# A change to a kernel

A Trainium2 kernel in raw Bass. Each change is traced through the code before it is run; then its result is given, and at the end why.

## The inputs

The reference program's inputs, by name, type and shape:

~~~text
L0_attn_a_hidden_states: float32 [2, 2048, 256]
L0_attn_a_Wq: float32 [256, 256]
L0_attn_a_Wk: float32 [256, 256]
L0_attn_a_Wv: float32 [256, 256]
L0_attn_a_Wc: float32 [256, 256]
L0_attn_a_terrace_mix: float32 [64]
L0_attn_a_index_decays: float32 [16, 64]
L0_attn_a_mega_decays: float32 [16]
L0_attn_b_w_gate: float32 [256, 4]
L0_attn_b_w_q: float32 [256, 128]
L0_attn_b_w_k: float32 [4, 256, 128]
L0_attn_b_w_v: float32 [4, 256, 256]
L0_attn_b_w_gk1: float32 [4, 256, 16]
L0_attn_b_w_gk2: float32 [4, 16, 128]
L0_attn_b_b_gk: float32 [4, 128]
L0_attn_b_w_ks: float32 [256, 128]
L0_attn_b_w_vs: float32 [256, 256]
L0_attn_b_w_gk1s: float32 [256, 16]
L0_attn_b_w_gk2s: float32 [16, 128]
L0_attn_b_b_gks: float32 [128]
L0_attn_b_w_g: float32 [256, 256]
L0_attn_b_w_o: float32 [256, 256]
L0_attn_b_norm_w: float32 [64]
L0_ffn_gate_w: float32 [16, 256]
L0_ffn_w_gate: float32 [16, 256, 128]
L0_ffn_w_up: float32 [16, 256, 128]
L0_ffn_w_down: float32 [16, 128, 256]
L0_ffn_ws_gate: float32 [256, 128]
L0_ffn_ws_up: float32 [256, 128]
L0_ffn_ws_down: float32 [128, 256]
~~~

## The kernel

This version passes the check below. Parts that the changes do not touch are left out, as marked.

~~~python
import numpy as np
import concourse.bass as bass
from concourse import mybir
from contextlib import ExitStack
F32 = mybir.dt.float32
BF16 = mybir.dt.bfloat16
U32 = mybir.dt.uint32
ALU = mybir.AluOpType
ACT = mybir.ActivationFunctionType
AX = mybir.AxisListType
ds = bass.ds
P = 128
B, L, D = 2, 2048, 256
T = B * L
KC = D // P
NT = L // P
LN_EPS = 1e-5
H, DH, SEG = 16, 16, 64
R = L // SEG
HH = H // 2
NOISE_EPS = 1e-5
MASKED = 1.0e30
CW = 512
EV = DH + 1
SCALE = float(DH) ** -0.5
Q_PARTS = ((0, 3), (0, 2), (0, 1))
K_REPS = (3, 2, 1)
SLOTS = 6
class Mem:
# ... lines 30 to 33 left out
    def sb(self, name, shape, dt=F32):
        return self.ctx.enter_context(self.nc.sbuf_tensor(self.tag + name, shape, dt))
    def ps(self, name, shape, dt=F32):
        return self.ctx.enter_context(self.nc.psum_tensor(self.tag + name, shape, dt))
# ... lines 38 to 48 left out
def make_identity(pool, ident, made):
    pool.memset(ident[:, :], 0.0).then_inc(made, 1)
# ... lines 51 to 53 left out
def phase_project(nc, x, wq, wk, wv, q_parts, k_parts, q_full, k_tok, v_tok, terrace_mix, index_decays, mega_decays,
                  tw, eid, decay, stream, sq, sk, kh, vh, vs,
                  ident, identb, mask):
    with ExitStack() as ctx:
        m = Mem(nc, ctx, "pj_")
        G = 4
        W = G * P
# ... lines 61 to 63 left out
        TW = SEG + P
# ... lines 65 to 74 left out
        part = m.sb("part", [P, 2, 4, 3, W], BF16)
# ... lines 76 to 97 left out
        def _(sp):
# ... lines 99 to 108 left out
            for u in range(2):
                sp.dma_start(tmix[u * SEG:(u + 1) * SEG, :], terrace_mix).then_inc(cin, 16)
                sp.dma_start(dec[u * SEG:(u + 1) * SEG, :], index_decays).then_inc(cin, 16)
            sp.dma_start(lam_raw[:, :], mega_decays.to_broadcast([R, H])).then_inc(cin, 16)
            for n in range(NS):
                b, st, u = n // NSB, n % NSB, n % 2
                if n == NSB + 1:
# ... lines 116 to 119 left out
                    for lo, hi in Q_PARTS:
                        for p in range(lo, hi):
                            sp.dma_start(sq[slot * DH:(slot + 1) * DH, 0, :], q_parts[p, 0:DH, :]).then_inc(head_in, 16)
                            slot += 1
                if n == NSB + 2:
                    slot = 0
                    for p, reps in enumerate(K_REPS):
                        for _ in range(reps):
                            sp.dma_start(sk[slot * DH:(slot + 1) * DH, 0, :], k_parts[p, 0:DH, :]).then_inc(head_in, 16)
# ... lines 129 to 131 left out
                    sp.dma_start(vs[0:SEG, 0, EV:NT * EV], v_tok[0, SEG:P, 0:(NT - 1) * EV]).then_inc(head_in, 16)
                    sp.dma_start(vs[SEG:P, 0, :], v_tok[0, 0:SEG, :]).then_inc(head_in, 16)
                for i, j in enumerate(ORDER):
# ... lines 135 to 142 left out
                    sp.dma_start(dst[:, b * D + half:b * D + half + P, st * W:(st + 1) * W].rearrange("s p t -> p s t"),
                                 part[:, u, j, :, :]).then_inc(stored[b][u], 16)
# ... lines 145 to 153 left out
            for j in range(1, P // R):
                sp.dma_start(decay[j * R:(j + 1) * R, :, :], decay[0:R, :, :]).then_inc(spread, 16)
            sp.wait_ge(spread, 16 * (P // R - 1))
# ... lines 157 to 162 left out
        def _(pool):
            pool.memset(eps[:, :], LN_EPS).then_inc(made, 1)
            pool.memset(ident[:, :], 0.0).then_inc(made, 1)
# ... lines 166 to 169 left out
            pool.iota(gap_i[:, :], pattern=[[1, R]], base=-1, channel_multiplier=-1).then_inc(cmade, 1)
# ... lines 171 to 175 left out
            pool.memset(mask32[SEG:P, 0:SEG], MASKED).then_inc(made, 1)
            pool.wait_ge(made, 6)
            pool.tensor_copy(identb[:, :], ident[:, :]).then_inc(made, 1)
# ... lines 179 to 183 left out
            pool.memset(mask[:, 1, 0:SEG], MASKED).then_inc(made, 1)
# ... lines 185 to 187 left out
            for n in range(NS):
                u = n % 2
                for j in range(2):
                    pool.wait_ge(s_c0, 4 * n + j + 3)
                    pool.tensor_tensor(rest[:, u, j, :], full[:, u, j, :], part[:, u, j, 0, :], ALU.subtract).then_inc(g_r, 1)
                for j in range(2):
                    pool.wait_ge(s_c1, 4 * n + j + 3)
                    pool.tensor_tensor(part[:, u, j, 2, :], rest[:, u, j, :], part[:, u, j, 1, :], ALU.subtract).then_inc(g_p2, 1)
            pool.wait_ge(g_p2, 2 * NS)
            pool.wait_ge(cdone, 3 + H)
            pool.affine_select(out=decay[0:R, :, :], in_=decay[0:R, :, :], compare_op=ALU.is_gt, fill=0.0, base=0,
                               pattern=[[0, H], [1, R]], channel_multiplier=-1).then_inc(cut, 1)
        @block.vector
        def _(dve):
# ... lines 202 to 221 left out
            for n in range(NS):
# ... lines 223 to 225 left out
                for i, j in ((0, 2), (1, 3)):
                    dve.wait_ge(s_full, 4 * n + i + 1)
                    nc.vector.tensor_copy(part[:, u, j, 0, :], full[:, u, j, :]).then_inc(s_c0, 1)
# ... lines 229 to 232 left out
                for i, j in ((0, 2), (1, 3)):
                    dve.wait_ge(s_r, 2 * n + i + 1)
                    nc.vector.tensor_copy(part[:, u, j, 1, :], rest[:, u, j, :]).then_inc(s_c1, 1)
                for i, j in ((2, 0), (3, 1)):
                    dve.wait_ge(s_full, 4 * n + i + 1)
                    nc.vector.tensor_copy(part[:, u, j, 0, :], full[:, u, j, :]).then_inc(s_c0, 1)
# ... lines 239 to 244 left out
                for i, j in ((2, 0), (3, 1)):
                    dve.wait_ge(g_r, 2 * n + j + 1)
                    nc.vector.tensor_copy(part[:, u, j, 1, :], rest[:, u, j, :]).then_inc(s_c1, 1)
# ... lines 248 to 255 left out
        def _(act):
            act.wait_ge(made, 1)
            def deviation(n):
                act.wait_ge(s_var, (n + 1) * G)
                nc.scalar.activation(std[:, n, :], mv[:, n, :, 1], ACT.Sqrt, bias=eps[:, 0:1]).then_inc(s_std, 1)
            def normalise(n):
# ... lines 262 to 264 left out
                for t in range(G):
                    ins = nc.scalar.activation(hn[:, t, :], x_s[:, n, t, :], ACT.Identity, bias=nbias[:, n, t:t + 1],
                                               scale=rstd[:, n, t:t + 1])
                ins.then_inc(s_hn, 1)
            def keep_turned(n):
                for k in range(KC):
# ... lines 271 to 273 left out
                    nc.scalar.copy(hT[:, n % 2, k, :], p_T[k][:, :]).then_inc(s_hT, 1)
            def keep_full(n, i):
# ... lines 276 to 280 left out
                nc.scalar.activation(full[:, n % 2, j, :], p_qk[(4 * n + i) % 3][:, :], ACT.Copy,
                                     scale=-SCALE if j < 2 else 1.0).then_inc(s_full, 1)
            def keep_v(n, i):
# ... lines 284 to 287 left out
                nc.scalar.copy(vv[:, b, :, :].rearrange("p h (t e) -> p t h e", e=EV)[:, t0:t0 + 2, :, 0:DH],
                               p_v[:, :, :].rearrange("p t (h e) -> p t h e", h=H)).then_inc(s_vv, 1)
            def keep_k(n, i):
                b, t0 = n // NSB, n % NSB * G + 2 * i
                act.wait_ge(s_kT, 2 * n + i + 1)
                nc.scalar.copy(kk[:, b, :, :].rearrange("p h (t e) -> p t h e", e=DH)[:, t0:t0 + 2, :, :],
                               p_k[i][:, :, :].rearrange("p t (h e) -> p t h e", h=H)).then_inc(s_kk, 1)
# ... lines 295 to 316 left out
            for u in range(2):
                nc.scalar.activation(eid[u * SEG:(u + 1) * SEG, :, u], dec[u * SEG:(u + 1) * SEG, :],
                                     ACT.Exp).then_inc(cdone, 1)
            act.wait_ge(s_lam, 2)
            for h in range(H):
                nc.scalar.activation(decay[0:R, h, :], gap[:, :], ACT.Exp, scale=lam[:, h:h + 1]).then_inc(cdone, 1)
        @block.tensor
        def _(pe):
            pe.wait_ge(made, 3)
            def turn(n):
# ... lines 327 to 329 left out
                for k in range(KC):
                    for t in range(G):
                        ins = nc.tensor.transpose(p_T[k][:, t * P:(t + 1) * P], hn[:, t, k * P:(k + 1) * P], ident[:, :])
# ... lines 333 to 341 left out
            def values(n, i):
                if n or i:
                    pe.wait_ge(s_vv, 2 * n + i)
                for t in range(2):
                    at = (2 * i + t) * P
                    for k in range(KC):
                        ins = nc.tensor.matmul(p_v[:, t, :], hT[:, n % 2, k, at:at + P], wv_s[:, k, :], start=(k == 0),
                                               stop=(k == KC - 1))
                ins.then_inc(s_v, 1)
            def turn_keys(n, i):
# ... lines 352 to 354 left out
                for t in range(2):
                    at = (2 * i + t) * P
                    for half in range(2):
                        ins = nc.tensor.transpose(p_k[i][:, t, half * P:(half + 1) * P],
                                                  full[:, n % 2, 2 + half, at:at + P], ident[:, :])
# ... lines 360 to 362 left out
            for n in range(NS):
# ... lines 364 to 366 left out
                values(n, 0)
                if n + 1 < NS:
                    turn(n + 1)
                values(n, 1)
                turn_keys(n, 0)
                turn_keys(n, 1)
CH = 1024
NQ = 4
KK = 3
QUADS = [(i, 7 - i, 8 + i, NT - 1 - i) for i in range(NQ)]
MISSING = 3.0e38
def phase_attend(nc, q_parts, k_parts, k_tok, v_tok, tw, eid, decay, sq, sk, kh, vh, vs, ident, identb, mask, Y, kv_dram, x, q_full, wc, kvc,
                 q0, x0, wc_s, own, state, keep):
# ... lines 380 to 386 stand in the diff
        NB = CH // P
        NS_B = 3
# ... lines 389 to 395 stand in the diff
            return g // NQ * UH + first[g % NQ] + k
        def unit_end(g):
            return unit(g, 0) + 1 + len(units[g % NQ])
        e_at = [P * t * (t - 1) // 2 for t in range(NT)]
        kvo = m.sb("kvo", [P, NT, KVW])
        E = m.sb("E", [P, P * NT * (NT - 1) // 2 + 4 * P])
        Tt = m.sb("Tt", [P, NQ, NQ, TW])
        TTs = m.sb("TTs", [P, 2, NQ * P])
        mn, rs = m.sb("mn", [P, NQ, NQ, KK]), m.sb("rs", [P, NQ, NQ, KK])
        top, diff = m.sb("top", [P, 2, NQ]), m.sb("diff", [P, 2, NQ, KK])
        f, fr = m.sb("f", [P, NQ, NQ, KK]), m.sb("fr", [P, NQ, KK])
        half = m.sb("half", [P, NQ, P // 2])
        tot, inv = m.sb("tot", [P, 2, NQ]), m.sb("inv", [P, 2, NQ])
        tot2, fi = m.sb("tot2", [P, NQ]), m.sb("fi", [P, NQ, KK])
# ... lines 410 to 416 stand in the diff
        M = m.ps("M", [P, CW])
        s_ready = m.sem("ready")
        qk_in = [m.sem(f"qk_in{u}") for u in range(2)]
        kv_in = [m.sem(f"kv_in{u}") for u in range(2)]
        QK_LOADS, KV_LOADS = 16 * 2 * SLOTS, 16 * 4
        s_S, s_mn, s_E = m.sem("S_written"), m.sem("minima"), m.sem("E_done")
        s_top, s_diff, s_f = m.sem("top"), m.sem("diff"), m.sem("f")
        s_half = m.sem("half_sums")
        s_ds, s_w, s_c2 = m.sem("diag_sums"), m.sem("weights"), m.sem("c2")
        s_tot, s_inv = m.sem("tot"), m.sem("inv")
        s_TT, s_TTs, s_O, s_invt, s_Y = m.sem("TT"), m.sem("TTs"), m.sem("OT"), m.sem("inv_t"), m.sem("Y")
        s_P, s_pc, s_pT, s_pTs = m.sem("pcs_mm"), m.sem("pcs_copy"), m.sem("pcsT_mm"), m.sem("pcsT_copy")
        s_kvo, s_KV, s_kvr, s_K2 = m.sem("kvo"), m.sem("KV"), m.sem("kvr"), m.sem("K2")
        s_own, kvc_in, s_keep = m.sem("own"), m.sem("kvc_in"), m.sem("keep")
        s_den, s_kvn, ahead = m.sem("den"), m.sem("kvn"), m.sem("ahead")
# ... lines 432 to 434 left out
        def _(sp):
            def load_qk(n):
                u, slot = n % 2, 0
                for lo, hi in Q_PARTS:
                    for part in range(lo, hi):
                        sp.dma_start(sq[slot * DH:(slot + 1) * DH, u, :],
                                     q_parts[part, n * DH:(n + 1) * DH, :]).then_inc(qk_in[u], 16)
                        slot += 1
                slot = 0
                for part, reps in enumerate(K_REPS):
                    for _ in range(reps):
                        sp.dma_start(sk[slot * DH:(slot + 1) * DH, u, :],
                                     k_parts[part, n * DH:(n + 1) * DH, :]).then_inc(qk_in[u], 16)
                        slot += 1
            def load_kv(n):
# ... lines 450 to 452 left out
                sp.dma_start(vs[0:SEG, u, EV:NT * EV], v_tok[n, SEG:P, 0:(NT - 1) * EV]).then_inc(kv_in[u], 16)
                sp.dma_start(vs[SEG:P, u, :], v_tok[n, 0:SEG, :]).then_inc(kv_in[u], 16)
            load_qk(1)
            load_kv(1)
            for n in range(NHEAD):
                if n + 2 < NHEAD:
# ... lines 459 to 461 left out
                    sp.wait_ge(s_kvo, n + 1)
                    load_kv(n + 2)
                sp.wait_ge(s_kvn, n + 1)
                sp.dma_start(kv_dram[n, :, :, :].rearrange("d r e -> r d e"),
                             kvn[:, n % 2, :].rearrange("r (d e) -> r d e", d=DH)).then_inc(kv_out[n % 2], 16)
                if n == H + 1:
                    for u in range(2):
                        sp.wait_ge(kv_out[u], 16 * (n // 2 + 1))
                    sp.dma_start(kvc[:, :, :, :], kv_dram[0:H, :, :, :].rearrange("(j h) d r e -> (h d) j r e", j=KC)
                                 ).then_inc(kvc_in, 16)
                    sp.dma_start(q0[:, :, :], q_full[:, 0:4 * P].rearrange("(k p) t -> p k t", k=KC)).then_inc(ahead, 16)
                    sp.dma_start(x0[:, :, :], rows(x, 0, 4)).then_inc(ahead, 16)
                    sp.dma_start(wc_s[:, :, :], wc).then_inc(ahead, 16)
            sp.wait_ge(ahead, 48)
            for u in range(2):
                sp.wait_ge(kv_out[u], 16 * (NHEAD // 2))
# ... lines 478 to 485 stand in the diff
            def differences(g):
                pool.wait_ge(s_top, g + 1)
                pool.tensor_tensor(diff[:, g % 2, :, :], mn[:, g % NQ, :, :],
                                   top[:, g % 2, :].unsqueeze(2).to_broadcast([P, NQ, KK]), ALU.subtract
                                   ).then_inc(s_diff, 1)
            def weights(g):
                q = g % NQ
                pool.wait_ge(s_f, g + 1)
                pool.wait_ge(s_ds, g + 1)
                pool.tensor_tensor(fr[:, :, :], f[:, q, :, :], rs[:, q, :, :], ALU.mult).then_inc(s_w, 1)
# ... lines 496 to 500 left out
                pool.tensor_tensor(fi[:, :, :], f[:, q, :, :], inv[:, g % 2, :].unsqueeze(2).to_broadcast([P, NQ, KK]),
# ... lines 502 to 505 left out
                h = g // NQ % H
                pool.tensor_tensor(c2[:, g % 2, :, :, PAD:PAD + 2],
                                   fi[:, :, :].unsqueeze(3).to_broadcast([P, NQ, KK, 2]),
                                   eid[:, h, :].unsqueeze(1).unsqueeze(1).to_broadcast([P, NQ, KK, 2]),
                                   ALU.mult).then_inc(s_c2, 1)
            def diag_sums(g):
                pool.wait_ge(s_E, unit(g, 0) + 1)
                w = P // 2
                pool.tensor_tensor(half[:, :, 0:w], Tt[:, g % NQ, :, SEG:SEG + w], Tt[:, g % NQ, :, SEG + w:TW], ALU.add
# ... lines 515 to 521 left out
                pool.wait_ge(s_half, step)
                pool.tensor_tensor(rs[:, g % NQ, :, 0], half[:, :, 0], half[:, :, 1], ALU.add).then_inc(s_ds, 1)
            def products(n, t0, t1):
                u = n % 2
                if t0 == 0:
                    if n:
                        pool.wait_ge(kv_in[u], (n // 2 + u) * KV_LOADS)
                    if n:
                        pool.wait_ge(s_KV, n)
# ... lines 531 to 537 stand in the diff
                    ins.then_inc(s_kvo, 1)
            differences(0)
            diag_sums(0)
            for g in range(NG):
                n, q = divmod(g, NQ)
                weights(g)
                if q == 3:
                    products(n, 0, 5)
                elif n and q == 0:
                    products(n - 1, 5, 10)
                elif n and q == 1:
                    products(n - 1, 10, NT)
                if g + 1 < NG:
                    differences(g + 1)
                    diag_sums(g + 1)
            products(NHEAD - 1, 5, NT)
# ... lines 554 to 571 left out
        def _(act):
            act.wait_ge(s_ready, 1)
            def window_exps(g):
                q = g % NQ
                v = unit(g, 0)
                if g >= NQ:
                    act.wait_ge(s_P, g - NQ + 1)
                act.wait_ge(s_mn, v + 1)
                for s in range(NQ):
                    at = s // 2 * CW + s % 2 * TW
                    ins = nc.scalar.activation(Tt[:, q, s, :], S[v % NS_B][:, at:at + TW], ACT.Exp,
                                               bias=mn[:, q, s, 0:1], scale=-1.0)
                ins.then_inc(s_E, 1)
# ... lines 585 to 595 stand in the diff
            def keep_pcs(n):
# ... lines 597 to 603 stand in the diff
                    act.wait_ge(s_KV, n)
                nc.scalar.copy(pcsT[:, :], M[:, :]).then_inc(s_pTs, 1)
            def keep_kvr(n):
# ... lines 607 to 613 stand in the diff
            for g in range(NG):
# ... lines 615 to 620 stand in the diff
                        if k == 1:
                            factors(g)
                        if n and k == 4 and q == 0:
# ... lines 624 to 631 stand in the diff
            keep_kvr(NHEAD - 1)
        @block.vector
        def _(dve):
            nc.vector.tensor_scalar(keep[:, :], tw[:, :], 1.0 / SCALE, -1.0 / SCALE, ALU.mult, ALU.add).then_inc(s_keep, 1)
            dve.wait_ge(s_ready, 1)
            def window_minima(g):
                v = unit(g, 0)
                dve.wait_ge(s_S, v + 1)
                nc.vector.tensor_reduce(
                    mn[:, g % NQ, :, 0].rearrange("p (b s) -> p b s", b=2),
                    S[v % NS_B][:, :].rearrange("p (b c) -> p b c", b=2)[:, :, 0:2 * TW].rearrange(
                        "p b (s c) -> p b s c", s=2), AX.X, ALU.min).then_inc(s_mn, 1)
# ... lines 644 to 652 stand in the diff
                nc.vector.tensor_reduce(top[:, g % 2, :], mn[:, q, :, :], AX.X, ALU.min).then_inc(s_top, 1)
            def inverses(g):
# ... lines 655 to 661 stand in the diff
            def outputs(g):
                n, q = divmod(g, NQ)
                b, h = divmod(n, H)
                o = M[:, 0:NQ * EV].rearrange("p (s e) -> p s e", s=NQ)
                dve.wait_ge(s_O, g + 1)
                nc.vector.reciprocal(inv_t[:, g % 2, :], o[:, :, DH]).then_inc(s_invt, 1)
                dve.wait_ge(s_invt, g + 1)
                for c in range(2):
                    ins = nc.vector.scalar_tensor_tensor(
                        Y[:, b * NT + c * 8 + q:b * NT + c * 8 + 8 - q:7 - 2 * q, h * DH:(h + 1) * DH], o[:, 2 * c:2 * c + 2, 0:DH], tw[:, 0:1],
                        inv_t[:, g % 2, 2 * c:2 * c + 2].unsqueeze(2).to_broadcast([P, 2, DH]), ALU.mult, ALU.mult)
                ins.then_inc(s_Y, 1)
# ... lines 674 to 680 stand in the diff
                if n >= 2:
                    dve.wait_ge(kv_out[u], n // 2 * 16)
                nc.vector.tensor_scalar(kvn[:, u, :], M[0:R, 0:DH * DH], rden[:, 0:1], None, ALU.mult).then_inc(s_kvn, 1)
            window_minima(0)
            for k in range(1, 1 + len(units[0])):
                minima(0, k)
            tops(0)
            for g in range(NG):
                n, q = divmod(g, NQ)
                if g + 1 == NG:
# ... lines 691 to 697 left out
                for k in range(1, 1 + len(units[(g + 1) % NQ])):
# ... lines 699 to 708 left out
            normalise(NHEAD - 1)
        @block.tensor
        def _(pe):
            def window(g):
                n, q = divmod(g, NQ)
                u, v = n % 2, unit(g, 0)
                if q == 0 and n:
                    pe.wait_ge(qk_in[u], (n // 2 + u) * QK_LOADS)
                if v >= NS_B:
                    pe.wait_ge(s_E, v - NS_B + 1)
                for b in range(2):
                    for x in STRIPS:
                        nc.tensor.matmul(S[v % NS_B][x, b * CW:b * CW + 2 * TW], identb[:, x],
                                         mask[:, 1 if q == 0 and b == 0 else 0, :], start=True, stop=True)
                    for s in range(2 * b, 2 * b + 2):
                        t = QUADS[q][s]
                        lo = 0 if t else SEG
                        at = b * CW + s % 2 * TW
                        for x in STRIPS:
                            ins = nc.tensor.matmul(S[v % NS_B][x, at + lo:at + TW],
                                                   sq[:, u, t * P + x.start:t * P + x.stop],
                                                   sk[:, u, t * P - SEG + lo:(t + 1) * P], start=False, stop=True,
                                                   skip_group_check=True)
                ins.then_inc(s_S, 1)
# ... lines 733 to 766 stand in the diff
                u = n % 2
                if q == 0 and n:
                    pe.wait_ge(kv_in[u], (n // 2 + u) * KV_LOADS)
                if g == 0:
                    pe.wait_ge(s_ready, 3)
                pe.wait_ge(s_TTs, g + 1)
                for s, t in enumerate(QUADS[q]):
                    for x in STRIPS:
                        v = vs if x.stop <= SEG else vh
                        ins = nc.tensor.matmul(M[x, s * EV:(s + 1) * EV], TTs[:, g % 2, s * P + x.start:s * P + x.stop],
                                               v[:, u, t * EV:(t + 1) * EV], start=True, stop=True)
                ins.then_inc(s_O, 1)
            touched = set()
            def add_to(j, cols, lhsT, rhs, n):
                ins = nc.tensor.matmul(pcs[j * R:(j + 1) * R, cols[0]:cols[1]].rearrange("p (b c) -> p b c", c=P),
# ... lines 782 to 784 left out
            def sums(g, s, parts):
                n, q = divmod(g, NQ)
                t = QUADS[q][s]
                if s == 0:
                    pe.wait_ge(s_c2, g + 1)
                    if q == 0 and n:
                        pe.wait_ge(s_pc, n)
                ins = None
                if 0 in parts:
                    ins = add_to(t % 4, (t // 4 * P, t // 4 * P + P), c2[:, g % 2, s, 0, PAD - 2 * t:PAD - 2 * t + R],
                                 Tt[:, q, s, SEG:TW].unsqueeze(1), n)
                for j, (c0, w) in enumerate(chunks(t)):
                    if j not in parts:
                        continue
                    for x in range(min(4, w // P)):
                        nb = (w // P - x + 3) // 4
                        at = e_at[t] + c0 + x * P
                        ins = add_to(x, (2 * j * P, (2 * j + nb) * P),
                                     c2[:, g % 2, s, 1 + j, PAD - 2 * t:PAD - 2 * t + R],
                                     E[:, at:at + nb * 4 * P].rearrange("p (b c) -> p b c", c=4 * P)[:, :, 0:P], n)
                if s == NQ - 1 and 1 in parts:
                    ins.then_inc(s_P, 1)
            def turn_pcs(n):
                pe.wait_ge(s_pc, n + 1)
                pe.wait_ge(s_Y, min(n * NQ + NQ + 2, NG))
# ... lines 810 to 831 stand in the diff
            def next_sums(g, s, parts):
                if g >= 1:
                    sums(g - 1, s, parts)
            def next_scores(g, k):
                if g + 1 < NG and k <= len(units[(g + 1) % NQ]):
                    scores(g + 1, k)
            for g in range(NG):
# ... lines 839 to 869 stand in the diff
        m = Mem(nc, ctx, "mg_")
        G = 2
        W = G * P
        NS = T // W
        SS = W // SEG
        LW = 2 * W
        ident = m.sb("ident", [P, P])
        kvc1 = m.sb("kvc1", [P, KC, R, DH])
        qs, x_s = m.sb("qT", [P, KC, T - LW]), m.sb("x", [P, (T - LW) // P, D])
# ... lines 879 to 885 left out
        varied, half, rstd, shift, nbias = (m.sb(k, [P, NR]) for k in ("varied", "half", "rstd", "shift", "nbias"))
# ... lines 887 to 891 left out
        def queries(n, k, t, s):
            at = n * W + t * P + s * SEG
            return q0[:, k, at:at + SEG] if at < LW else qs[:, k, at - LW:at - LW + SEG]
# ... lines 895 to 897 left out
        def _(sp):
            for c in range(1, NS // 2):
                at = slice((c - 1) * LW, c * LW)
# ... lines 901 to 903 left out
                if c == 1:
                    sp.dma_start(kvc1[:, :, :, :], kv_dram[H:2 * H, :, :, :].rearrange("(j h) d r e -> (h d) j r e", j=KC)
                                 ).then_inc(kv_in, 16)
        @block.gpsimd
        def _(pool):
            pool.memset(ident[:, :], 0.0).then_inc(made, 1)
            pool.wait_ge(made, 1)
            pool.affine_select(out=ident[:, :], in_=ident[:, :], compare_op=ALU.not_equal, fill=1.0, base=0,
# ... lines 912 to 938 left out
        def _(act):
            for n in range(NS):
# ... lines 941 to 943 left out
                nc.scalar.copy(yT[:, n % 2, :, :], p_T[n % 2][:, :, :]).then_inc(s_yT, 1)
                if n >= 7 and n % 2 and (n - 7) // 2 < K:
                    k = (n - 7) // 2
                    act.wait_ge(s_rstd, 4 * (k + 1))
                    for a in range(k * 4, (k + 1) * 4):
                        nc.scalar.activation(hx[:, a, 0:D], Y[:, a, :], ACT.Identity, bias=nbias[:, a:a + 1],
                                             scale=rstd[:, a:a + 1]).then_inc(s_hn, 1)
# ... lines 951 to 1037 left out
def phase_moe(nc, acc, tw, gate, w_gu, w_down, xs, yb, memory_rows, x_out, tag, hx, K):
    with ExitStack() as ctx:
# ... lines 1040 to 1042 left out
        W = G * P
# ... lines 1044 to 1051 left out
        ident = m.sb("ident", [P, P])
# ... lines 1053 to 1065 left out
        varied, half = m.sb("varied", [P, NTT]), m.sb("half", [P, NTT])
# ... lines 1067 to 1080 left out
        before, step_at = m.sb("before", [P, NE]), m.sb("step_at", [P, NE])
# ... lines 1082 to 1095 left out
        bank = [m.ps(f"b{j}", [P, W]) for j in range(8)]
# ... lines 1097 to 1213 left out
        def _(act):
            def front(n):
                act.wait_ge(s_rstd, 4 * (1 + sum(n >= z for _, z in SETS)))
                for t in range(G):
                    nc.scalar.activation(hx[:, n * G + t, 0:D], acc[:, n * G + t, :], ACT.Identity,
                                         bias=nbias[:, n * G + t:n * G + t + 1],
                                         scale=rstd[:, n * G + t:n * G + t + 1]).then_inc(s_hn, 1)
# ... lines 1221 to 1225 left out
            for n in range(NS):
                u = n % 2
                for k in range(KC):
# ... lines 1229 to 1231 left out
                    nc.scalar.copy(hT[:, u, k, :], p_T[k][:, :]).then_inc(s_hT, 1)
# ... lines 1233 to 1237 left out
                nc.scalar.activation(ex[:, :, :], p_l[:, 0:G * NE].rearrange("p (g e) -> p g e", g=G), ACT.Exp,
                                     scale=-1.0).then_inc(s_ex, 1)
# ... lines 1240 to 1246 left out
            for t in range(NTILE + 1):
                if t < NTILE:
# ... lines 1249 to 1251 left out
                    nc.scalar.copy(xT[:, t % 2, :, :].rearrange("p k t -> p (k t)"), p_T[t % 2][:, 0:D]).then_inc(s_xTs, 1)
# ... lines 1253 to 1261 left out
        def _(dve):
# ... lines 1263 to 1284 left out
            for n in range(NS):
# ... lines 1286 to 1330 left out
                nc.vector.tensor_reduce(slot_f[:, :, :], mine[:, :, :, :], AX.X, ALU.add).then_inc(s_chain, 1)
# ... lines 1332 to 1353 left out
            nc.vector.tensor_reduce(pe_j[:, :], before[:, :], AX.X, ALU.add).then_inc(s_spread, 1)
            nc.vector.tensor_tensor(step_at[:, :], step_at[:, :], before[:, :], ALU.mult).then_inc(s_spread, 1)
            dve.wait_ge(s_spread, 3)
            nc.vector.tensor_reduce(row_j[:, :], step_at[:, :], AX.X, ALU.add).then_inc(s_spread, 1)
            nc.vector.tensor_scalar(spread[:, 0, :], ident[:, :], pe_j[:, 0:1], None, ALU.mult).then_inc(s_spread, 1)
# ... lines 1359 to 1362 left out
            nc.vector.tensor_scalar(spread[:, 1, :], ident[:, :], row_j[:, 0:1], None, ALU.mult).then_inc(s_spread, 1)
# ... lines 1364 to 1404 left out
        def _(pe):
# ... lines 1406 to 1500 left out
            def turn_h(t):
# ... lines 1502 to 1504 left out
                nc.tensor.transpose(bank[2 + t % 2][:, 0:P], hd[:, t % 2, :], ident[:, :]).then_inc(s_hT2, 1)
# ... lines 1506 to 1528 left out
GH, GK, GV = 4, 32, 64
# ... lines 1530 to 1532 left out
def phase_route(nc, acc, tw_f, yb, w_gate, gx, hT_dram, tw_dram, weights, w_gk1t, w_gk2, w12):
    with ExitStack() as ctx:
# ... lines 1535 to 1537 left out
        W = G * P
# ... lines 1539 to 1541 left out
        ident = m.sb("ident", [P, P])
# ... lines 1543 to 1546 left out
        half = m.sb("half", [P, NTT])
# ... lines 1548 to 1659 left out
        def _(act):
            act.wait_ge(made, 14)
            def front(n):
                t0 = first_tile(n)
                act.wait_ge(s_rstd, 4 * (1 + sum(n >= z for _, z in SETS)))
                for t in range(G):
                    at = n * G + t
                    nc.scalar.activation(hx[:, t0 + t, 0:D], acc[:, t0 + t, :], ACT.Identity,
                                         bias=nbias[:, at:at + 1], scale=rstd[:, at:at + 1]).then_inc(s_hn, 1)
            def keep(n):
                u = n % 2
                for k in range(KC):
# ... lines 1672 to 1675 left out
                    nc.scalar.copy(hT[:, u, k, :], p_T[k][:, :]).then_inc(s_hT, 1)
            front(0)
            keep(0)
            for n in range(NS):
                act.wait_ge(s_dist, n + 1)
                nc.scalar.activation(ex[:, :, :], dist[:, :, :], ACT.Exp).then_inc(s_ex, 1)
# ... lines 1682 to 1685 left out
            for e in range(MS):
                act.wait_ge(w12_mm, e + 1)
                nc.scalar.copy(w12[:, e, :, :].rearrange("p k n -> p (k n)"), p_T[e % 2][:, 0:KC * P]).then_inc(w12_in, 1)
        @block.vector
        def _(dve):
# ... lines 1691 to 1714 left out
            for n in range(NS):
# ... lines 1716 to 1719 left out
                nc.vector.tensor_reduce(mx[:, :], logit, AX.X, ALU.max).then_inc(s_chain, 1)
# ... lines 1721 to 1726 left out
                nc.vector.tensor_reduce(esum[:, :], ex[:, :, :], AX.X, ALU.add).then_inc(s_chain, 1)
# ... lines 1728 to 1774 left out
                nc.vector.tensor_reduce(slot_f[:, :, :], mine[:, :, :, :], AX.X, ALU.add).then_inc(s_tw, 1)
# ... lines 1776 to 1836 left out
def phase_gla(nc, gx, hT_dram, wq, wk, wv, w12, bg, yb, o_dram, ident, later, won, wo, nw):
    with ExitStack() as ctx:
        m = Mem(nc, ctx, "gl_")
        U = 4
        UP = U * P
        BK = 64
        BH = BK // 2
        NCHUNK = CAP // P
        NG = NCHUNK * (B + 1)
        NSTATE = B * NM + B
        BLOCKS = (4, 8, 16, 32, 64)
        BASE, TOP = 0, len(BLOCKS) + 1
# ... lines 1849 to 1864 left out
        X, Y = m.sb("X", [P, 2, TOP + 1, UP]), m.sb("Y", [P, 2, TOP + 1, UP])
# ... lines 1866 to 1870 left out
        small = m.sb("small", [P, 2, GH, 2, BK])
# ... lines 1872 to 1875 left out
        S = m.ps("S", [P, GH, 512])
        O = m.ps("O", [P, 512])
        GB = [m.ps(f"GB{j}", [P, 512]) for j in range(3)]
        def part(lo, width):
# ... lines 1880 to 1885 left out
        turned = [m.sem(f"turned{u}") for u in range(2)]
# ... lines 1887 to 1890 left out
        s_sc, s_mask, s_diag, s_far, s_cross, s_out, s_y, s_pu, s_S, s_bd = (
            m.sem(k) for k in ("sc", "mask", "diag", "far", "cross", "out", "y", "pu", "S", "bd"))
# ... lines 1893 to 1911 left out
        def _(sp):
# ... lines 1913 to 1920 left out
            def load_turned(a):
                if a >= 2:
                    sp.wait_ge(s_v, 2 * (a - 2) + 2)
                for k in range(KC):
                    for c in range(2):
                        sp.dma_start(hT[:, a % 2, k, 2 * c:2 * c + 2, :], hT_v[a // (B + 1), k, c]).then_inc(turned[a % 2], 16)
# ... lines 1927 to 2036 left out
        def _(act):
# ... lines 2038 to 2046 left out
            def gates(a):
# ... lines 2048 to 2050 left out
                if shared(a):
                    nc.scalar.activation(zb[:, :], GB[2][:, :], ACT.Identity, bias=bg[:, NM:NM + 1]).then_inc(s_zb, 1)
                else:
                    for u in range(U):
                        ins = nc.scalar.activation(zb[:, u * P:(u + 1) * P], GB[2][:, u * P:(u + 1) * P], ACT.Identity,
                                                   bias=bg[:, u:u + 1])
# ... lines 2057 to 2060 left out
                nc.scalar.activation(az[:, :], az[:, :], ACT.Exp, scale=-1.0).then_inc(s_gate, 1)
                act.wait_ge(s_gate, 3 * a + 2)
                nc.scalar.activation(ln[:, :], az[:, :], ACT.Ln, bias=1.0).then_inc(s_gate, 1)
            def exp_whole(a):
# ... lines 2065 to 2069 left out
                nc.scalar.activation(eP[:, :], c[:, :], ACT.Exp, scale=1.0 / GATE_NORM).then_inc(s_ex, 1)
            def exps(a):
                act.wait_ge(s_r, a + 1)
                nc.scalar.activation(eR[:, :], r[:, :], ACT.Exp, scale=1.0 / GATE_NORM).then_inc(s_ex, 1)
                act.wait_ge(s_d, 3 * a + 3)
                nc.scalar.activation(eD[:, :], d[:, :], ACT.Exp, scale=1.0 / GATE_NORM).then_inc(s_ex, 1)
                nc.scalar.activation(eN[:, :], d[:, :], ACT.Exp, scale=-1.0 / GATE_NORM).then_inc(s_ex, 1)
            def carry(a, levels):
                z = a % 2
                for i in levels:
# ... lines 2080 to 2089 left out
                    nc.scalar.copy(x1[:, :, 0:s], x0[:, :, 0:s]).then_inc(s_Xc, 1)
# ... lines 2091 to 2096 left out
            def keep_far(i, p):
# ... lines 2098 to 2100 left out
                nc.scalar.copy(A[0:BK, p, :, :, BK:P], far_at[0:BK, :, :, :]).then_inc(s_far, 1)
# ... lines 2102 to 2108 left out
            def keep_kE(i):
# ... lines 2110 to 2112 left out
                nc.scalar.copy(kE[:, :, :].rearrange("p u k -> p (u k)"), O[:, :]).then_inc(s_kE, 1)
            def keep_y(i, p):
# ... lines 2115 to 2121 left out
                nc.scalar.copy(ysb[:, q % NY, :, :].rearrange("p v n -> p (v n)"), O[:, :]).then_inc(s_y, 1)
# ... lines 2123 to 2285 left out
        def _(pe):
# ... lines 2287 to 2305 left out
            def gate(a):
                if shared(a):
                    pe.wait_ge(turned[a % 2], (a // (B + 1) // 2 + 1) * 64)
# ... lines 2309 to 2465 left out
def phase_final(nc, acc, hT_dram, o_dram, yb, ident, wg, won, tw, hT, hx):
    with ExitStack() as ctx:
        m = Mem(nc, ctx, "fn_")
        G = 4
        W = G * P
        NS = T // W
        NB = 3
        half = m.sb("half", [P, G * GH])
# ... lines 2474 to 2478 left out
        sq, silu = m.sb("sq", [P, 2, G * D]), m.sb("silu", [P, 2, G * D])
# ... lines 2480 to 2487 left out
        s_g, s_silu, s_mix, s_sq, s_gated, s_inv, s_y = (
            m.sem(k) for k in ("g", "silu", "mix", "sq", "gated", "inv", "y"))
# ... lines 2490 to 2535 left out
        def _(act):
# ... lines 2537 to 2552 left out
            for n in range(NS):
                for k in range(KC):
# ... lines 2555 to 2557 left out
                    nc.scalar.copy(yT[:, k, :], p_T[:, k, :]).then_inc(s_yT, 1)
# ... lines 2559 to 2562 left out
            for a in range(G):
                nc.scalar.activation(hx[:, a, 0:D], acc[:, a, :], ACT.Identity, bias=nbias[:, a:a + 1],
                                     scale=rstd[:, a:a + 1]).then_inc(s_hn, 1)
# ... lines 2566 to 2661 left out
def build(nc, a, ctx):
# ... lines 2663 to 2669 left out
    Y = whole(nc.sbuf_tensor("stream", [P, B * NT, D], F32))
    tw = whole(nc.sbuf_tensor("stream_tw", [P, NTT, TOPK], F32))
    with ExitStack() as shared:
        gate_w = shared.enter_context(nc.sbuf_tensor("am_gate", [P, 1], F32))
        eid = shared.enter_context(nc.sbuf_tensor("am_eid", [P, H, 2], F32))
        decay = shared.enter_context(nc.sbuf_tensor("am_decay", [P, H, R], F32))
        sq = shared.enter_context(nc.sbuf_tensor("am_sq", [SLOTS * DH, 2, L], BF16))
        sk = shared.enter_context(nc.sbuf_tensor("am_sk", [SLOTS * DH, 2, L], BF16))
# ... lines 2678 to 2680 left out
        ident = shared.enter_context(nc.sbuf_tensor("am_ident", [P, P], F32))
# ... lines 2682 to 2700 left out
    with ExitStack() as shared:
        def tile(name, shape):
            return shared.enter_context(nc.sbuf_tensor("ready_" + name, shape, F32))
        ident, wg, won = tile("ident", [P, P]), tile("wg", [P, KC, D]), tile("won", [P, KC, D])
        wo, nw = tile("wo", [P, KC, D]), tile("nw", [P, 1])
        tw_b, hT = tile("tw_b", [P, NTT, TOPK]), tile("hT", [P, 2, KC, 4 * P])
        with ExitStack() as kept:
            def early(name, shape):
                return kept.enter_context(nc.sbuf_tensor("ready_" + name, shape, F32))
# ... lines 2710 to 2722 left out
def kernel(**inputs):
    import concourse.bacc as bacc
    from concourse.bass_utils import run_bass_kernel_spmd
    def chunks(w):
        return np.ascontiguousarray(w.reshape(KC, P, -1).transpose(1, 0, 2))
    def stacked(w, shared):
        return np.concatenate([w, shared[None]]).reshape(len(w) + 1, KC, P, -1).transpose(2, 0, 1, 3)
    def part(prefix):
# ... lines 2731 to 2767 left out
~~~

## The check

Each version is built for the chip and then run in the instruction-level simulator with its race detector on. The run must end, and the outputs must be finite and agree with the reference within bounds. A version can fail by a data race, a semaphore race, a deadlock, NaN or inf, wrong values, a read of memory that it has not written, or a refusal by the build. The simulator fills memory that was never written with NaN and refuses most reads of bytes that still belong to an earlier tile. The race detector takes semaphore waits and drains, with what follows from them, as order. Queue order serves between TensorE's matmuls and transposes, except in the row-tile case below; on another engine it does not order a compute instruction's write after an earlier compute instruction's read, whatever the distance. It also counts as data races, when nothing orders them, two engines on one PSUM bank and 32-partition quadrant, reads included; two matmuls from different row tiles of one tiling mode into one bank and quadrant; and two Pool instructions in which different Q7 cores both read or both write the same 16 partitions, the cores being counted from each operand's start partition. A wait on an engine's compute instruction covers its earlier compute instructions. Most reads of SBUF or PSUM bytes last written under another tensor's name are refused, padding included.

## Change 1, to the kernel above

~~~diff
--- before.py
+++ after.py
@@ -380,7 +380,7 @@
     with ExitStack() as ctx:
         m = Mem(nc, ctx, "at_")
         TW = SEG + P
-        KVW = DH * DH + 1
+        KVW = DH * DH
         NHEAD = B * H
         NG = NHEAD * NQ
         PAD = R - 2
@@ -389,7 +389,13 @@
         STRIPS = [slice(x, x + R) for x in range(0, P, R)]
         def chunks(t):
             return [(c, min(CH, t * P - c)) for c in range(0, t * P, CH)]
-        units = [[(s, j, c0, w) for s, t in enumerate(QUADS[q]) for j, (c0, w) in enumerate(chunks(t))] for q in range(NQ)]
+        def blocks(q):
+            every = [(s, j, c0, w) for s, t in enumerate(QUADS[q]) for j, (c0, w) in enumerate(chunks(t))]
+            small = [[b for b in every if b[3] == w] for w in sorted({b[3] for b in every if b[3] <= CW})]
+            paired = [pair for pair in small if len(pair) == 2]
+            alone = [[b] for b in every if not any(b in pair for pair in paired)]
+            return alone + paired
+        units = [blocks(q) for q in range(NQ)]
         first = [sum(1 + len(u) for u in units[:q]) for q in range(NQ + 1)]
         UH = first[NQ]
         def unit(g, k):
@@ -410,7 +416,7 @@
         c2 = m.sb("c2", [P, 2, NQ, KK, 2 * PAD + 2])
         inv_t = m.sb("inv_t", [P, 2, NQ])
         pcs_s, pcsT = m.sb("pcs_s", [P, CW]), m.sb("pcsT", [P, CW])
-        kvr, kvn = m.sb("kvr", [P, KVW]), m.sb("kvn", [R, 2, DH * DH])
+        kvr, kvn = m.sb("kvr", [P, KVW + 1]), m.sb("kvn", [R, 2, DH * DH])
         den, rden = m.sb("den", [R, 1]), m.sb("rden", [R, 1])
         S = [m.ps(f"S{j}", [P, CH]) for j in range(NS_B)]
         pcs = m.ps("pcs", [P, CW])
@@ -478,8 +484,7 @@
         @block.gpsimd
         def _(pool):
             pool.memset(mn[:, :, :, :], MISSING)
-            pool.memset(rs[:, :, :, :], 0.0)
-            pool.memset(kvo[:, :, DH * DH:KVW], 1.0).then_inc(s_ready, 1)
+            pool.memset(rs[:, :, :, :], 0.0).then_inc(s_ready, 1)
             pool.memset(c2[:, :, :, :, :], 0.0).then_inc(s_ready, 1)
             pool.memset(vs[0:SEG, :, 0:EV], 0.0).then_inc(s_ready, 1)
             pool.wait_ge(s_ready, 3)
@@ -531,7 +536,7 @@
                 k3 = kh[:, u, :].rearrange("p (t d) -> p t d", t=NT)
                 v3 = vh[:, u, :].rearrange("p (t e) -> p t e", t=NT)
                 for t in range(t0, t1):
-                    ins = pool.tensor_tensor(kvo[:, t, 0:DH * DH].rearrange("p (d e) -> p d e", d=DH),
+                    ins = pool.tensor_tensor(kvo[:, t, :].rearrange("p (d e) -> p d e", d=DH),
                                              k3[:, t, :].unsqueeze(2).to_broadcast([P, DH, DH]),
                                              v3[:, t, 0:DH].unsqueeze(1).to_broadcast([P, DH, DH]), ALU.mult)
                 if t1 == NT:
@@ -585,11 +590,13 @@
             def exps(g, k):
                 q = g % NQ
                 v = unit(g, k)
-                s, j, c0, w = units[q][k - 1]
-                at = e_at[QUADS[q][s]] + c0
                 act.wait_ge(s_mn, v + 1)
-                nc.scalar.activation(E[:, at:at + w], S[v % NS_B][:, 0:w], ACT.Exp, bias=mn[:, q, s, 1 + j:2 + j],
-                                     scale=-1.0, accum_out=rs[:, q, s, 1 + j:2 + j]).then_inc(s_E, 1)
+                for i, (s, j, c0, w) in enumerate(units[q][k - 1]):
+                    at = e_at[QUADS[q][s]] + c0
+                    ins = nc.scalar.activation(E[:, at:at + w], S[v % NS_B][:, i * CW:i * CW + w], ACT.Exp,
+                                               bias=mn[:, q, s, 1 + j:2 + j], scale=-1.0,
+                                               accum_out=rs[:, q, s, 1 + j:2 + j])
+                ins.then_inc(s_E, 1)
             def factors(g):
                 act.wait_ge(s_diff, g + 1)
                 nc.scalar.activation(f[:, g % NQ, :, :], diff[:, g % 2, :, :], ACT.Exp, scale=-1.0).then_inc(s_f, 1)
@@ -597,7 +604,8 @@
                 act.wait_ge(s_P, (n + 1) * NQ)
                 if n:
                     act.wait_ge(s_pT, n)
-                nc.scalar.copy(pcs_s[:, :], pcs[:, :]).then_inc(s_pc, 1)
+                    act.wait_ge(s_K2, n)
+                nc.scalar.activation(pcs_s[:, :], pcs[:, :], ACT.Copy, accum_out=kvr[:, KVW:KVW + 1]).then_inc(s_pc, 1)
             def keep_pcsT(n):
                 act.wait_ge(s_pT, n + 1)
                 if n:
@@ -607,7 +615,7 @@
                 act.wait_ge(s_KV, n + 1)
                 if n:
                     act.wait_ge(s_K2, n)
-                nc.scalar.copy(kvr[:, :], M[:, 0:KVW]).then_inc(s_kvr, 1)
+                nc.scalar.copy(kvr[:, 0:KVW], M[:, 0:KVW]).then_inc(s_kvr, 1)
             window_exps(0)
             for k in range(1, 1 + len(units[0])):
                 exps(0, k)
@@ -615,6 +623,8 @@
                 n, q = divmod(g, NQ)
                 if g + 1 < NG:
                     window_exps(g + 1)
+                    if n and q == 3:
+                        keep_kvr(n - 1)
                     last = len(units[(g + 1) % NQ])
                     for k in range(1, 1 + last):
                         exps(g + 1, k)
@@ -624,8 +634,7 @@
                             keep_pcs(n - 1)
                         if n and k == 5 and q == 1:
                             keep_pcsT(n - 1)
-                        if n and k == 5 and q == 2:
-                            keep_kvr(n - 1)
+            keep_kvr(NHEAD - 2)
             factors(NG - 1)
             keep_pcs(NHEAD - 1)
             keep_pcsT(NHEAD - 1)
@@ -644,9 +653,16 @@
             def minima(g, k):
                 q = g % NQ
                 v = unit(g, k)
-                s, j, c0, w = units[q][k - 1]
+                at = [s * KK + 1 + j for s, j, c0, w in units[q][k - 1]]
+                w = units[q][k - 1][0][3]
                 dve.wait_ge(s_S, v + 1)
-                nc.vector.tensor_reduce(mn[:, q, s, 1 + j:2 + j], S[v % NS_B][:, 0:w], AX.X, ALU.min).then_inc(s_mn, 1)
+                if len(at) == 1:
+                    nc.vector.tensor_reduce(mn[:, q, :, :].rearrange("p s k -> p (s k)")[:, at[0]:at[0] + 1],
+                                            S[v % NS_B][:, 0:w], AX.X, ALU.min).then_inc(s_mn, 1)
+                else:
+                    nc.vector.tensor_reduce(mn[:, q, :, :].rearrange("p s k -> p (s k)")[:, at[0]:at[1] + 1:at[1] - at[0]],
+                                            S[v % NS_B][:, :].rearrange("p (i c) -> p i c", i=2)[:, :, 0:w], AX.X, ALU.min
+                                            ).then_inc(s_mn, 1)
             def tops(g):
                 q = g % NQ
                 dve.wait_ge(s_mn, unit_end(g))
@@ -655,7 +671,7 @@
                 dve.wait_ge(s_tot, g + 1)
                 nc.vector.reciprocal(inv[:, g % 2, :], tot[:, g % 2, :]).then_inc(s_inv, 1)
             def keep_transposed(g):
-                dve.wait_ge(s_TT, 2 * g + 2)
+                dve.wait_ge(s_TT, g + 1)
                 if g >= 2:
                     dve.wait_ge(s_O, g - 1)
                 nc.vector.tensor_copy(TTs[:, g % 2, :], M[:, :]).then_inc(s_TTs, 1)
@@ -674,7 +690,7 @@
             def normalise(n):
                 u = n % 2
                 dve.wait_ge(s_K2, n + 1)
-                nc.vector.tensor_scalar(den[:, :], M[0:R, DH * DH:KVW], NOISE_EPS, None, ALU.add).then_inc(s_den, 1)
+                nc.vector.tensor_scalar(den[:, :], M[0:R, KVW:KVW + 1], NOISE_EPS, None, ALU.add).then_inc(s_den, 1)
                 dve.wait_ge(s_den, 2 * n + 1)
                 nc.vector.reciprocal(rden[:, :], den[:, :]).then_inc(s_den, 1)
                 dve.wait_ge(s_den, 2 * n + 2)
@@ -733,34 +749,34 @@
             def scores(g, k):
                 n, q = divmod(g, NQ)
                 u, v = n % 2, unit(g, k)
-                s, j, c0, w = units[q][k - 1]
-                t = QUADS[q][s]
                 if v >= NS_B:
                     pe.wait_ge(s_E, v - NS_B + 1)
-                for c in range(0, w, CW):
-                    cw = min(CW, w - c)
-                    for x in STRIPS:
-                        ins = nc.tensor.matmul(S[v % NS_B][x, c:c + cw], sq[:, u, t * P + x.start:t * P + x.stop],
-                                               sk[:, u, c0 + c:c0 + c + cw], start=True, stop=True)
+                for i, (s, j, c0, w) in enumerate(units[q][k - 1]):
+                    t = QUADS[q][s]
+                    for c in range(0, w, CW):
+                        cw = min(CW, w - c)
+                        at = i * CW + c
+                        for x in STRIPS:
+                            ins = nc.tensor.matmul(S[v % NS_B][x, at:at + cw], sq[:, u, t * P + x.start:t * P + x.stop],
+                                                   sk[:, u, c0 + c:c0 + c + cw], start=True, stop=True)
                 ins.then_inc(s_S, 1)
-            def transposes(g, e):
+            def turned(g):
                 q = g % NQ
-                if e == 0:
-                    pe.wait_ge(s_E, unit(g, 0) + 1)
-                    if g:
-                        pe.wait_ge(s_Y, g)
-                    if g >= NQ and q == 2:
-                        pe.wait_ge(s_pTs, g // NQ)
-                    if g >= NQ and q == 3:
-                        pe.wait_ge(s_kvr, g // NQ)
-                    if g >= 2 * NQ and q == 0:
-                        pe.wait_ge(s_kvn, g // NQ - 1)
-                else:
-                    pe.wait_ge(s_TT, 2 * g + 1)
-                half = slice(e * SEG, (e + 1) * SEG)
+                pe.wait_ge(s_E, unit(g, 0) + 1)
+                if g:
+                    pe.wait_ge(s_Y, g)
+                if g >= NQ and q == 2:
+                    pe.wait_ge(s_pTs, g // NQ)
+                if g >= NQ and q == 3:
+                    pe.wait_ge(s_kvr, g // NQ)
+                if g >= 2 * NQ and q == 0:
+                    pe.wait_ge(s_kvn, g // NQ - 1)
                 for s in range(NQ):
-                    ins = nc.tensor.transpose(M[:, s * P + e * SEG:s * P + (e + 1) * SEG],
-                                              Tt[half, q, s, e * SEG:e * SEG + P], ident[half, half])
+                    for e in range(2):
+                        for x in STRIPS:
+                            ins = nc.tensor.matmul(M[x, s * P + e * SEG:s * P + (e + 1) * SEG],
+                                                   Tt[:, q, s, e * SEG + x.start:e * SEG + x.stop],
+                                                   ident[:, e * SEG:(e + 1) * SEG], start=True, stop=True)
                 ins.then_inc(s_TT, 1)
             def values(g):
                 n, q = divmod(g, NQ)
@@ -810,22 +826,26 @@
                 if n == NHEAD - 1:
                     pe.wait_ge(s_kvn, n)
                 for j in range(4):
-                    ins = nc.tensor.transpose(M[:, j * P:(j + 1) * P], pcs_s[:, j * P:(j + 1) * P], ident[:, :])
+                    for x in STRIPS:
+                        ins = nc.tensor.matmul(M[x, j * P:(j + 1) * P], pcs_s[:, j * P + x.start:j * P + x.stop], ident[:, :],
+                                               start=True, stop=True)
                 ins.then_inc(s_pT, 1)
-            def products(n):
-                pe.wait_ge(s_pTs, n + 1)
-                pe.wait_ge(s_kvo, n + 1)
-                pe.wait_ge(s_Y, min(n * NQ + NQ + 3, NG))
-                for t in range(NT):
+            def products(n, part):
+                if part == 0:
+                    pe.wait_ge(s_pTs, n + 1)
+                    pe.wait_ge(s_kvo, n + 1)
+                    pe.wait_ge(s_Y, min(n * NQ + NQ + 3, NG))
+                for t in range(part * NT // 2, (part + 1) * NT // 2):
                     j = t % 4
                     ins = nc.tensor.matmul(M[j * R:(j + 1) * R, 0:KVW],
                                            pcsT[:, t // 4 * P + j * R:t // 4 * P + (j + 1) * R], kvo[:, t, :],
                                            start=(t < 4), stop=(t >= NT - 4))
-                ins.then_inc(s_KV, 1)
+                if part == 1:
+                    ins.then_inc(s_KV, 1)
             def decayed(n):
                 pe.wait_ge(s_kvr, n + 1)
                 pe.wait_ge(s_Y, min(n * NQ + NQ + 4, NG))
-                nc.tensor.matmul(M[0:R, 0:KVW], decay[:, n % H, :], kvr[:, :], start=True, stop=True).then_inc(s_K2, 1)
+                nc.tensor.matmul(M[0:R, 0:KVW + 1], decay[:, n % H, :], kvr[:, :], start=True, stop=True).then_inc(s_K2, 1)
             window(0)
             for k in range(1, 1 + len(units[0])):
                 scores(0, k)
@@ -839,31 +859,31 @@
                 n, q = divmod(g, NQ)
                 if g + 1 < NG:
                     window(g + 1)
+                if n and q == 3:
+                    products(n - 1, 1)
                 next_sums(g, 0, (0, 1))
                 next_scores(g, 1)
-                transposes(g, 0)
+                turned(g)
+                next_scores(g, 2)
                 next_sums(g, 1, (0, 1))
-                next_scores(g, 2)
-                transposes(g, 1)
                 next_sums(g, 2, (0,))
                 next_scores(g, 3)
+                values(g)
                 next_sums(g, 2, (1,))
-                values(g)
                 next_scores(g, 4)
-                next_sums(g, 3, (0,))
+                next_sums(g, 3, (0, 1))
                 next_scores(g, 5)
-                next_sums(g, 3, (1,))
                 if n and q == 1:
                     turn_pcs(n - 1)
                 if n and q == 2:
-                    products(n - 1)
+                    products(n - 1, 0)
                 if n and q == 3:
                     decayed(n - 1)
-                next_scores(g, 6)
             for s, parts in ((0, (0, 1)), (1, (0, 1)), (2, (0, 1)), (3, (0, 1))):
                 sums(NG - 1, s, parts)
             turn_pcs(NHEAD - 1)
-            products(NHEAD - 1)
+            products(NHEAD - 1, 0)
+            products(NHEAD - 1, 1)
             decayed(NHEAD - 1)
 def phase_merge(nc, x, q_full, Y, kvc, q0, x0, wc_s, kv_dram, own, state, keep, hx, K):
     with ExitStack() as ctx:
~~~

### Trace

1. Hunks in order.
- `KVW` becomes 256, so `kvo` loses its ones column.
- `units` now comes from `blocks(q)`, which puts two equal narrow chunks into one unit.
- `kvr` is `[P, KVW + 1]`, still 257 wide.
- The `kvo` memset is gone and the `rs` memset increments `s_ready`. Pool writes `kvo[:, t, :]`.
- `exps` loops over a unit's members. `keep_pcs` adds a wait on `s_K2` and writes `accum_out` to `kvr[:, 256]`.
- `keep_kvr` copies 256 columns and moves to q==3 behind `window_exps(g + 1)`, plus one call after the loop.
- `minima` handles pairs. `keep_transposed` waits `s_TT >= g + 1`. `normalise` reads column 256.
- `scores` handles pairs. `turned` replaces the two half transposes. `turn_pcs` uses matmuls.
- `products` is split in two parts, `decayed` covers 257 columns, and the PE order is reshuffled.

2. Units by hand.
- q0 has t = 0, 7, 8, 15, giving widths 896, 1024, 1024, 896: no small ones, 4 units.
- q1 has 128, 768, 1024, 128, 1024, 768: four alone plus one pair, 5 units.
- q2 has 256, 640, 1024, 256, 1024, 640: 5 units.
- q3 has 384, 512, 1024, 384, 1024, 512: two alone plus two pairs, 4 units.

`first` is 0, 5, 11, 17, 22 and `UH` is 22. PE calls `next_scores` for k = 1 to 5, which covers the longest list, so dropping k = 6 loses nothing.

3. Do the k conditions on ACT still fire? `k == 4 and q == 0` runs over `units[1]`, length 5: yes. `k == 5 and q == 1` runs over `units[2]`, length 5: yes. The old `k == 5 and q == 2` would run over `units[3]`, length 4, and never fire; it is the one that moved. The DVE loop body is left out. Work it does for every g had to fit k <= 4 already, because `units[0]` had four members before.

4. Pair indices in `minima`. Members (s0,j0) and (s2,j1) give `at` = 1 and 8, slice `1:9:7`, elements 1 and 8. In q3 the 512 pair is (s1,j0), (s3,j1): 4 and 11, slice `4:12:7`, inside 12. The input is `S` viewed as 2 by 512, cut to w, giving `[P, 2, w]` reduced to `[P, 2]`. `scores` writes at `i * CW`, one bank per member, at most 512 columns. `exps` reads the same place, with bias and accumulator columns `1 + j` of its s. All agree.

5. Unit semaphores. `s_S`, `s_mn` and `s_E` each rise once per unit; in `exps` the second activation carries the increment and covers the first. PE refills slot v%3 after `s_E >= v - 2`, so unit v-3 is finished on ACT, which itself waited for its minimum on DVE. No two engines meet on an S bank.

6. Startup. `s_ready` now gets `rs`, `c2`, `vs`: three increments, and the waits for 1 and 3 remain reachable. The first covers the `mn` memset in front of it. `kvo` is read only in columns 0 to 255, all written by Pool for t = 0..15. No unwritten column is left.

7. Is the denominator the same number? The ones column gave row j*32+r the sum over t = j, j+4, j+8, j+12 and all keys of `pcsT[p, t//4*P + j*R + r]`, which is `pcs[j*R + r, t//4*P + p]`. That is the whole row of 512 columns. `accum_out` over `pcs[:, :]` sums the same row into the same partition of `kvr`. The accumulator output is FP32 and can go with any function, since the Trainium skill (ScalarE activation tables) says it adds the results along the free dimension whichever table is read. `exps` reuses its `rs` columns every head through the same operand, so a fresh value per instruction is expected.

8. Races on `kvr[:, 256]`. `keep_pcs(n)` waits `s_K2 >= n`, so `decayed(n-1)` has read. `decayed(n)` waits `s_kvr >= n + 1`, an ACT increment after `keep_pcs(n)`. `normalise` reads M column 256, written by `decayed` over 257 columns. Closed by `act.wait_ge(s_K2, n)`.

9. `turned`. Output [m, c] is the sum over p of `Tt[p, e*64 + x.start + m] * ident[p, e*64 + c]`, namely `Tt[e*64+c, e*64+x.start+m]`: what the half transpose gave. Now all 128 partitions take part; could 0 times inf make NaN? `Tt` is exp(min - S), at most 1, and masked entries give 0. The 32 by 64 blocks fill all 512 columns of M in all four strips. Every matmul uses K = 128, hence one row tile, and strips are column tiles, which the Trainium skill (PSUM) allows in one bank. The removed mid wait on `s_TT` separated two row tiles that no longer exist. One increment per g matches `s_TT >= g + 1`. `turn_pcs` works out alike: `pcs_s[c, j*P + x.start + m]`.

10. Split `products` in M. Part 0 at the end of g = 4n+2 covers t = 0..7 with start on t < 4; part 1 in g = 4n+3 covers 8..15. Only `window(g + 1)` stands between, and it writes S. Each j owns a quadrant, so `start` clears only its own bits. Does another user enter M? `turned` at q==3 waits `s_kvr >= n`, behind `keep_kvr(n-1)`, behind `s_KV >= n`. `outputs(4n+2)` was awaited by part 0: (n-1)*4+7 = 4n+3. The bank is exclusive.

11. Deadlock in the middle, g = 4n+3.
- PE issues `window(g+1)`, then part 1, with no new wait. ACT's `window_exps(g+1)` needs `s_P >= g - 2`, given in PE iteration g-2, and the window minimum. Then `keep_kvr(n-1)` needs part 1.
- `turned(g)` needs that. DVE must therefore run `window_minima(g+1)` before `keep_transposed(g)`. Those DVE lines are left out, and nothing printed shows the opposite order; a small risk stays.
- Pool's `products(n, 0, 5)` waits `s_KV >= n` after `weights(g)`, which follows `factors(g)` on ACT, itself behind `keep_kvr`. No cycle.

12. Head change, g = 4n: `keep_pcs(n-1)` waits `s_P >= 4n`, given by `sums(4n-1, 3)`, and `s_K2 >= n-1`, given by `decayed(n-2)` at g = 4n-1. `scores(g+1, 5)` needs only unit k = 2 exponentiated and the next window needs k = 3, both ahead of `keep_pcs` on ACT. At g = 4n+1 `keep_pcsT` follows `exps(g+1, 5)`, whose scores precede `turn_pcs`. Open.

13. Sums. With parts `(0, 1)` for s = 3, `ins` is from chunk j = 1, which t = 15, 14, 13, 12 all have, so `s_P` rises once per g. `window_exps(g)` waits for `sums(g-4)`, and `turned(g-4)` precedes it on PE, so `Tt` and `E` reuse is ordered.

14. The end. In the loop `keep_kvr` runs for 0..29; the call after it gives 30 and the last gives 31: 32 in all. At g = 127 PE issues `products(30, 1)`, ACT's `keep_kvr(30)` follows, then `turned(127)` with `s_kvr >= 31`. `decayed(30)` gives `s_K2 = 31`, which `keep_pcs(31)` needs; `factors(127)` precedes it on ACT, so the final sums proceed. `turn_pcs(31)`, both parts and `decayed(31)` follow in order.

15. No fault was found. The riskiest new access is `accum_out=kvr[:, KVW:KVW + 1]`, closed by `act.wait_ge(s_K2, n)` and by `pe.wait_ge(s_kvr, n + 1)`. What remains is the unprinted DVE order in step 11. The forecast is a pass.

Verdict before the run: it passes the check (chance of passing: 84 in 100).

### Result

The version passed the check.

## Why change 1 passed

A near version failed with a data race:

~~~text
PsumBankConflict: PSUM bank conflict (core 0): Activation READ(at_M) and the earlier PE WRITE(at_M) both use PSUM bank 7, partitions 0-31, and nothing orders them: the earlier instruction is PE instruction #1282 and engine Activation is only synchronized with PE instructions through #1262.
Prior Instruction I-13026 :  PE Matmult out=[dt.float32@at_M_set+128:[[512, 32], [1, 64]]] in=[dt.float32@am_ident_set:[[128, 128], [1, 64]], dt.float32@at_Tt_set+2496:[[3072, 128], [1, 32]]] start_tensor_calc=True stop_tensor_calc=True tile_size=(128, 32) tile_position=(0, 0) 
[cut]
~~~

From that version to this one:

~~~diff
--- before.py
+++ after.py
@@ -635,4 +635,5 @@
                         if n and k == 5 and q == 1:
                             keep_pcsT(n - 1)
+            keep_kvr(NHEAD - 2)
             factors(NG - 1)
             keep_pcs(NHEAD - 1)
@@ -767,6 +768,7 @@
                 if g >= NQ and q == 2:
                     pe.wait_ge(s_pTs, g // NQ)
+                if g >= NQ and q == 3:
+                    pe.wait_ge(s_kvr, g // NQ)
                 if g >= 2 * NQ and q == 0:
-                    pe.wait_ge(s_kvr, g // NQ - 1)
                     pe.wait_ge(s_kvn, g // NQ - 1)
                 for s in range(NQ):
~~~

The easiest place to break is M, one PSUM bank shared by PE, Activation and DVE. In group 4n+3 PE ends `products(n - 1, 1)`, Activation copies M in `keep_kvr(n - 1)`, and PE then overwrites M in `turned(g)`. What keeps this right is `if g >= NQ and q == 3: pe.wait_ge(s_kvr, g // NQ)`: `keep_kvr(n - 1)` brings `s_kvr` to n, which is g // NQ.

The near version lacked that wait, and its `turned` tested `s_kvr` only at q == 0, one group later. Its message names a PE write to `at_M_set+128` reading `at_Tt_set+2496`. A Tt row is 3072 elements and 2496 = 3·768 + 192, so this is q = 3, s = 1, e = 0, first strip of `turned`. The Activation read is `keep_kvr`, the read of M that the missing wait orders: the other one, in `keep_pcsT`, is already awaited through `s_pTs` at q == 2.

The wait also needs its increment at the last head: at g = 127 it asks for 31, while the loop gives only 30. `keep_kvr(NHEAD - 2)` supplies it. Without that call PE would hang in `turned(127)`, ahead of `decayed(30)`, which also waits for 31 (not run).

The deciding rule, two engines on one bank and quadrant unordered, comes from the message; the PSUM page of the Trainium skill also calls such an overlap in time a hardware error.

The trace in hindsight. The forecast was right. Step 10 decided it, with "`turned` at q==3 waits `s_kvr >= n`", and step 14 recounted the last head: 0 to 29 in the loop, then 30 and 31. Step 15 ranked the `accum_out` column as riskiest, while the near run broke at M, which step 10 had closed. Steps 3 and 11 rested on the left-out DVE loop, and step 7 on an expectation that the accumulator starts fresh. Step 12 ended "Open" although its waits are all met. The pass settles these doubts for the simulator; it shows nothing of the chip.

To carry over. When a PSUM read is moved to another point of a loop, check that the next writer of that bank has a wait that covers that read before it writes. Then count whether the read's increment still occurs for the last head, outside the loop's guard.
